# A change to a kernel

A Trainium2 kernel in Tile. Each change is traced through the code before it is run; then its result is given, and at the end why.

## The inputs

From the reference program:

~~~python
kernel_name = 'mk_adaln_attn_ffn_d1_seqx_r8_8ddb86'
~~~

The reference program's inputs, by name, type and shape:

~~~text
x: float32 [4, 256, 256]
fside_BxSxS_0: float32 [4, 256, 256]
cond_512: float32 [4, 64]
L0_cond_w: float32 [256]
L0_cond_u: float32 [256]
L0_attn_W_in: float32 [256, 256]
L0_attn_b_in: float32 [256]
L0_attn_W_gate: float32 [256, 256]
L0_attn_b_gate: float32 [256]
L0_attn_forget_lambda: float32 [256]
L0_cond2_w: float32 [256]
L0_cond2_u: float32 [256]
L0_ffn_w_router: float32 [8, 256]
L0_ffn_wg: float32 [8, 640, 256]
L0_ffn_wu: float32 [8, 640, 256]
L0_ffn_wd: float32 [8, 256, 640]
L0_ffn_sg: float32 [2, 640, 256]
L0_ffn_su: float32 [2, 640, 256]
L0_ffn_sd: float32 [2, 256, 640]
~~~

## The kernel

This version passes the check below.

~~~python
from contextlib import ExitStack
import concourse.bass as bass
import concourse.tile as tile
from concourse import mybir
from concourse.masks import make_identity
from concourse._compat import with_exitstack
F32 = mybir.dt.float32
AF = mybir.ActivationFunctionType
ALU = mybir.AluOpType
AX = mybir.AxisListType
PSUM = bass.MemoryType.PSUM
P = 128
B, T, C, TD = 4, 256, 256, 64
NT = B * T
NC = C // P
TH = 512
NH = NT // TH
BH = TH // T
E, I, NSH = 8, 640, 2
NI = I // P
NTT = NT // P
GU = 2 * NC * I
EXP_MIN = -88.0
W1, U1, B_IN, B_GATE, LAM, W2, U2 = range(7)
@with_exitstack
def adaln_attn_ffn(ctx: ExitStack, tc, xT, sideT, cond, par, wio, wr, wgu, wd, outT):
    nc = tc.nc
    const = ctx.enter_context(tc.tile_pool(name="const", bufs=1))
    keep = ctx.enter_context(tc.tile_pool(name="keep", bufs=1))
    front = ctx.enter_context(tc.tile_pool(name="front", bufs=1))
    small = ctx.enter_context(tc.tile_pool(name="small", bufs=1))
    wpool = ctx.enter_context(tc.tile_pool(name="weights", bufs=3))
    ffn = ctx.enter_context(tc.tile_pool(name="ffn", bufs=3))
    ps_gu = ctx.enter_context(tc.tile_pool(name="ps_gu", bufs=2, space=PSUM))
    ps_acc = ctx.enter_context(tc.tile_pool(name="ps_acc", bufs=1, space=PSUM))
    par_sb = const.tile([P, 7, NC], F32, name="par_sb")
    nc.sync.dma_start(par_sb, par)
    cond_sb = const.tile([P, B, TD], F32, name="cond_sb")
    nc.scalar.dma_start(cond_sb, cond.partition_broadcast(P))
    side = [keep.tile([P, NC, TH], F32, name=f"side{h}") for h in range(NH)]
    xs = [keep.tile([P, NC, TH], F32, name=f"x{h}") for h in range(NH)]
    wio_sb = const.tile([P, 2, NC, C], F32, name="wio_sb")
    wr_sb = const.tile([P, NC, E], F32, name="wr_sb")
    nc.sync.dma_start(side[0], sideT[:, :, 0:TH])
    nc.scalar.dma_start(xs[0], xT[:, :, 0:TH])
    nc.sync.dma_start(wio_sb, wio)
    nc.scalar.dma_start(wr_sb, wr)
    for h in range(1, NH):
        nc.sync.dma_start(side[h], sideT[:, :, bass.ts(h, TH)])
        nc.scalar.dma_start(xs[h], xT[:, :, bass.ts(h, TH)])
    def load_expert(s):
        gu = wpool.tile([P, 2, NC, I], F32, tag="gu", name=f"gu{s}")
        nc.sync.dma_start(gu, wgu[s])
        dn = wpool.tile([P, NI, C], F32, tag="dn", name=f"dn{s}")
        nc.sync.dma_start(dn, wd[s])
        return gu, dn
    ident = const.tile([P, P], F32, name="ident")
    make_identity(nc, ident)
    eps = const.tile([P, 1], F32, name="eps")
    nc.gpsimd.memset(eps, 1e-6)
    earlier = const.tile([P, 1, E, E], F32, name="earlier")
    nc.gpsimd.memset(earlier, 0.0)
    for e in range(1, E):
        nc.gpsimd.memset(earlier[:, :, e, 0:e], 1.0)
    def pcol(j):
        return par_sb[:, j, :]
    def tiny(name, n=NC):
        return small.tile([P, n], F32, name=name)
    tf = tiny("tf", B)
    nc.vector.tensor_reduce(tf, cond_sb, AX.X, ALU.add)
    nc.vector.tensor_scalar(tf, tf, EXP_MIN, None, ALU.max)
    nc.scalar.activation(tf, tf, AF.Exp, scale=-1.0)
    nc.vector.tensor_scalar(tf, tf, 1.0, None, ALU.add)
    nc.vector.reciprocal(tf, tf)
    half_tf = tiny("half_tf", B)
    nc.vector.tensor_scalar(half_tf, tf, 0.5, 0.5, ALU.mult, ALU.add)
    out_tf = const.tile([P, B], F32, name="out_tf")
    nc.vector.tensor_scalar(out_tf, tf, 0.2, 0.8, ALU.mult, ALU.add)
    decays = []
    for n, j in ((1, W1), (2, W2)):
        ew = tiny(f"ew{n}")
        nc.scalar.activation(ew, pcol(j), AF.Exp)
        nc.scalar.activation(ew, ew, AF.Exp, scale=-1.0)
        dec = const.tile([P, NC, B], F32, name=f"decay{n}")
        for c in range(NC):
            nc.vector.tensor_scalar(dec[:, c, :], half_tf, ew[:, c : c + 1], None, ALU.mult)
        decays.append(dec)
    lam = pcol(LAM)
    y = tiny("y")
    nc.vector.tensor_scalar(y, lam, -1.0, None, ALU.mult)
    nc.vector.tensor_tensor(y, y, lam, ALU.min)
    nc.scalar.activation(y, y, AF.Exp)
    s = tiny("s")
    nc.vector.tensor_scalar(s, y, 2.0, None, ALU.add)
    nc.vector.reciprocal(s, s)
    nc.vector.tensor_tensor(s, s, y, ALU.mult)
    s2 = tiny("s2")
    nc.vector.tensor_tensor(s2, s, s, ALU.mult)
    ser = tiny("ser")
    nc.vector.tensor_scalar(ser, s2, 1.0 / 17.0, None, ALU.mult)
    for k in (15, 13, 11, 9, 7, 5, 3):
        nc.vector.scalar_tensor_tensor(ser, ser, 1.0 / k, s2, ALU.add, ALU.mult)
    nc.vector.scalar_tensor_tensor(ser, ser, 1.0, s, ALU.add, ALU.mult)
    relu = tiny("relu")
    nc.vector.tensor_scalar(relu, lam, 0.0, None, ALU.max)
    sp = tiny("sp")
    nc.vector.scalar_tensor_tensor(sp, ser, 2.0, relu, ALU.mult, ALU.add)
    sp8 = const.tile([P, NC], F32, name="sp8")
    nc.vector.tensor_scalar(sp8, sp, -8.0, None, ALU.mult)
    sp4 = const.tile([P, NC], F32, name="sp4")
    nc.vector.tensor_scalar(sp4, sp, -4.0, None, ALU.mult)
    def exps(h):
        ek = front.tile([P, NC, TH], F32, tag="ek", name=f"ek{h}", bufs=2)
        nc.vector.tensor_scalar(ek, side[h], 30.0, None, ALU.min)
        nc.scalar.activation(ek, ek, AF.Exp)
        ekv = front.tile([P, NC, TH], F32, tag="ekv", name=f"ekv{h}", bufs=2)
        nc.gpsimd.tensor_tensor(ekv, ek, side[h], ALU.mult)
        ds = []
        for n, j in ((1, U1), (2, U2)):
            d = front.tile([P, NC, TH], F32, tag=f"d{n}", name=f"d{n}_{h}", bufs=2)
            for c in range(NC):
                nc.vector.tensor_scalar(
                    d[:, c, :], side[h][:, c, :], par_sb[:, j, c : c + 1], 30.0, ALU.add, ALU.min
                )
            nc.scalar.activation(d, d, AF.Exp)
            nc.gpsimd.tensor_tensor(d, d, ek, ALU.subtract)
            dv = front.tile([P, NC, TH], F32, tag=f"dv{n}", name=f"dv{n}_{h}", bufs=2)
            nc.gpsimd.tensor_tensor(dv, d, side[h], ALU.mult)
            ds.append((d, dv))
        return [(ek, ekv, *d) for d in ds]
    def quotient(h, n, ek, ekv, d, dv):
        sums = []
        for name, src, own in (("num", ekv, dv), ("den", ek, d)):
            f = front.tile([P, NC, TH], F32, tag="f" + name, name=f"f{name}{n}_{h}")
            r = front.tile([P, NC, TH], F32, tag="r" + name, name=f"r{name}{n}_{h}")
            for c in range(NC):
                for b in range(BH):
                    bb = h * BH + b
                    a = decays[n - 1][:, c, bb : bb + 1].to_broadcast([P, T])
                    cut = slice(b * T, (b + 1) * T)
                    fwd = src[:, c, cut]
                    nc.vector.tensor_tensor_scan(f[:, c, cut], a, fwd, 0.0, ALU.mult, ALU.add)
                    nc.vector.tensor_tensor_scan(
                        r[:, c, cut][:, ::-1], a, fwd[:, ::-1], 0.0, ALU.mult, ALU.add
                    )
            nc.vector.tensor_tensor(f, f, r, ALU.add)
            nc.vector.tensor_tensor(f, f, own, ALU.add)
            sums.append(f)
        num, den = sums
        nc.vector.tensor_scalar(den, den, 1e-8, None, ALU.max)
        nc.vector.reciprocal(den, den)
        q = front.tile([P, NC, TH], F32, tag=f"q{n}", name=f"q{n}_{h}")
        for b in range(BH):
            bb = h * BH + b
            cut = slice(b * T, (b + 1) * T)
            nc.vector.scalar_tensor_tensor(
                q[:, :, cut], num[:, :, cut], out_tf[:, bb : bb + 1], den[:, :, cut], ALU.mult, ALU.mult
            )
        return q
    def wkv_out(out, r, q, tag):
        sg = front.tile([P, NC, TH], F32, tag="sgr", name=f"sgr{tag}")
        nc.scalar.activation(sg, r, AF.Sigmoid)
        nc.gpsimd.tensor_tensor(out, sg, q, ALU.mult)
    x2 = [keep.tile([P, NC, TH], F32, name=f"x2_{h}") for h in range(NH)]
    xt = [keep.tile([P, NC, TH], F32, name=f"xt_{h}") for h in range(NH)]
    def recurrence(h, q):
        xc = front.tile([P, NC, TH], F32, tag="xc", name=f"xc{h}")
        wkv_out(xc, xs[h], q, f"a{h}")
        gate = front.tile([P, NC, TH], F32, tag="gate", name=f"gate{h}")
        xb = front.tile([P, NC, TH], F32, tag="xb", name=f"xb{h}")
        for which, dst, bias in ((1, gate, B_GATE), (0, xb, B_IN)):
            for m in range(NC):
                pg = ps_gu.tile([P, TH], F32, tag=("pu", "pg")[which], name=f"pio{which}_{h}_{m}")
                for k in range(NC):
                    nc.tensor.matmul(
                        pg, wio_sb[:, which, k, bass.ts(m, P)], xc[:, k, :],
                        start=(k == 0), stop=(k == NC - 1),
                    )
                nc.scalar.activation(dst[:, m, :], pg, AF.Sigmoid, bias=par_sb[:, bias, m : m + 1])
        nc.gpsimd.tensor_tensor(xb, xb, xc, ALU.mult)
        al = front.tile([P, NC, TH], F32, tag="al", name=f"al{h}")
        be = gate
        for m in range(NC):
            nc.scalar.activation(al[:, m, :], gate[:, m, :], AF.Exp, scale=sp8[:, m : m + 1])
        for m in range(NC):
            nc.scalar.activation(be[:, m, :], gate[:, m, :], AF.Tanh, scale=sp4[:, m : m + 1])
        for _ in range(2):
            nc.vector.scalar_tensor_tensor(be, al, 1.0, be, ALU.add, ALU.mult)
        nc.scalar.activation(be, be, AF.Sqrt, bias=eps, scale=-1.0)
        nc.vector.tensor_tensor(xb, xb, be, ALU.mult)
        hs = front.tile([P, NC, TH], F32, tag="sgr", name=f"hs{h}")
        for c in range(NC):
            for b in range(BH):
                cut = slice(b * T, (b + 1) * T)
                nc.vector.tensor_tensor_scan(
                    hs[:, c, cut], al[:, c, cut], xb[:, c, cut], 0.0, ALU.mult, ALU.add
                )
        nc.vector.tensor_tensor(x2[h], xs[h], hs, ALU.add)
    def route():
        pl = ps_gu.tile([P, NTT, E], F32, tag="pg", name="plogits")
        for t in range(NTT):
            h, at = divmod(t * P, TH)
            for k in range(NC):
                nc.tensor.matmul(
                    pl[:, t, :], xt[h][:, k, at : at + P], wr_sb[:, k, :], start=(k == 0), stop=(k == NC - 1)
                )
        sc = small.tile([P, NTT, E], F32, name="scores")
        nc.vector.tensor_scalar(sc, pl, EXP_MIN, None, ALU.max)
        nc.scalar.activation(sc, sc, AF.Exp, scale=-1.0)
        nc.vector.tensor_scalar(sc, sc, 1.0, None, ALU.add)
        nc.vector.reciprocal(sc, sc)
        full = [P, NTT, E, E]
        other = sc.unsqueeze(2).to_broadcast(full)
        mine = sc.unsqueeze(3).to_broadcast(full)
        gt = small.tile(full, F32, name="gt")
        eq = small.tile(full, F32, name="eq")
        nc.vector.tensor_tensor(gt, other, mine, ALU.is_gt)
        nc.vector.tensor_tensor(eq, other, mine, ALU.is_equal)
        nc.vector.tensor_tensor(eq, eq, earlier.to_broadcast(full), ALU.mult)
        nc.vector.tensor_tensor(gt, gt, eq, ALU.add)
        rank = small.tile([P, NTT, E], F32, name="rank")
        nc.vector.tensor_reduce(rank, gt, AX.X, ALU.add)
        comb = small.tile([P, NTT, E], F32, name="comb")
        nc.vector.scalar_tensor_tensor(comb, rank, 1.5, sc, ALU.is_lt, ALU.mult)
        total = small.tile([P, NTT, 1], F32, name="total")
        nc.vector.tensor_reduce(total, comb, AX.X, ALU.add)
        nc.vector.reciprocal(total, total)
        nc.vector.tensor_tensor(comb, comb, total.to_broadcast([P, NTT, E]), ALU.mult)
        return comb
    def spread(comb, e):
        cb = ffn.tile([P, NT], F32, tag="cb", name=f"cb{e}", bufs=2)
        for h in range(NH):
            pt = ps_gu.tile([P, TH], F32, tag=("pg", "pu")[h % 2], name=f"pcb{e}_{h}")
            for j in range(TH // P):
                t = h * (TH // P) + j
                nc.tensor.transpose(
                    pt[:, bass.ts(j, P)], comb[:, t, e : e + 1].to_broadcast([P, P]), ident
                )
            nc.scalar.copy(cb[:, bass.ts(h, TH)], pt)
        return cb
    acc = [
        [ps_acc.tile([P, TH], F32, tag=f"acc{h}_{m}", name=f"acc{h}_{m}") for m in range(NC)]
        for h in range(NH)
    ]
    first, last = (0, 0), (NSH + E - 1, NI - 1)
    def gate_up(s, h, i):
        gu = experts[s][0]
        name = f"{s}_{h}_{i}"
        pg = ps_gu.tile([P, TH], F32, tag="pg", name=f"pg{name}")
        pu = ps_gu.tile([P, TH], F32, tag="pu", name=f"pu{name}")
        for g, ps in ((0, pg), (1, pu)):
            for k in range(NC):
                nc.tensor.matmul(
                    ps, gu[:, g, k, bass.ts(i, P)], xt[h][:, k, :], start=(k == 0), stop=(k == NC - 1)
                )
        sg = ffn.tile([P, TH], F32, tag="sg", name=f"sg{name}")
        nc.scalar.activation(sg, pg, AF.Sigmoid)
        if s >= NSH:
            nc.gpsimd.tensor_tensor(sg, sg, combs[s][:, bass.ts(h, TH)], ALU.mult)
        act = ffn.tile([P, TH], F32, tag="act", name=f"act{name}")
        nc.vector.tensor_tensor(act, pg, sg, ALU.mult)
        nc.vector.tensor_tensor(act, pu, act, ALU.mult)
        return act
    def down(unit, act):
        s, h, i = unit
        for m in range(NC):
            nc.tensor.matmul(
                acc[h][m], experts[s][1][:, i, bass.ts(m, P)], act,
                start=((s, i) == first), stop=((s, i) == last),
            )
        if (s, i) == last:
            for m in range(NC):
                o = ffn.tile([P, TH], F32, tag="out", name=f"out{h}_{m}", bufs=2)
                nc.vector.tensor_tensor(o, acc[h][m], x2[h][:, m, :], ALU.add)
                nc.sync.dma_start(outT[:, m, bass.ts(h, TH)], o)
    pending = []
    def run(s, h):
        for i in range(NI):
            unit = s, h, i
            act = gate_up(*unit)
            if pending:
                down(*pending.pop())
            pending.append((unit, act))
    experts = {s: load_expert(s) for s in range(NSH)}
    combs = {}
    first_wkv, second_wkv = {}, {}
    def begin(h):
        first_wkv[h], second_wkv[h] = exps(h)
    def middle(h):
        recurrence(h, quotient(h, 1, *first_wkv[h]))
    def end(h):
        wkv_out(xt[h], x2[h], quotient(h, 2, *second_wkv[h]), f"b{h}")
    begin(0)
    middle(0)
    end(0)
    begin(1)
    run(0, 0)
    middle(1)
    run(1, 0)
    end(1)
    run(0, 1)
    comb = route()
    run(1, 1)
    for s in range(NSH, NSH + E):
        experts[s] = load_expert(s)
        combs[s] = spread(comb, s - NSH)
        for h in range(NH):
            run(s, h)
    down(*pending.pop())
def kernel(**inputs):
    import numpy as np
    import concourse.bacc as bacc
    from concourse.bass_utils import run_bass_kernel_spmd
    a = {k: np.asarray(v) for k, v in inputs.items()}
    def channels(v):
        return v.transpose(2, 0, 1).reshape(NC, P, NT).transpose(1, 0, 2)
    def contracted(w):
        *lead, m, k = w.shape
        w = np.moveaxis(w.reshape(*lead, m, k // P, P), -1, len(lead))
        return np.moveaxis(w, -1, -2)
    names = ["L0_cond_w", "L0_cond_u", "L0_attn_b_in", "L0_attn_b_gate", "L0_attn_forget_lambda", "L0_cond2_w", "L0_cond2_u"]
    arrays = {
        "xT": channels(a["x"]),
        "sideT": channels(a["fside_BxSxS_0"]),
        "cond": a["cond_512"],
        "par": np.stack([a[n].reshape(NC, P).T for n in names], axis=1),
        "wio": np.stack([contracted(a["L0_attn_W_in"]), contracted(a["L0_attn_W_gate"])], axis=1),
        "wr": contracted(a["L0_ffn_w_router"]),
        "wgu": np.stack(
            [
                contracted(np.concatenate([a["L0_ffn_sg"], a["L0_ffn_wg"]])),
                contracted(np.concatenate([a["L0_ffn_su"], a["L0_ffn_wu"]])),
            ],
            axis=2,
        ),
        "wd": contracted(np.concatenate([a["L0_ffn_sd"], a["L0_ffn_wd"]])),
    }
    arrays = {f"in_{k}": np.ascontiguousarray(v) for k, v in arrays.items()}
    nc = bacc.Bacc("TRN2", target_bir_lowering=False, num_devices=1)
    args = [
        nc.dram_tensor(n, v.shape, mybir.dt.from_np(v.dtype), kind="ExternalInput").ap()
        for n, v in arrays.items()
    ]
    out = nc.dram_tensor("outT", (P, NC, NT), F32, kind="ExternalOutput").ap()
    with tile.TileContext(nc) as tc:
        adaln_attn_ffn(tc, *args, out)
    r = run_bass_kernel_spmd(nc, [arrays], core_ids=[0])
    got = r.results[0]["outT"]
    return np.ascontiguousarray(got.transpose(1, 0, 2).reshape(C, B, T).transpose(1, 2, 0))
~~~

## The check

Each version is built for the chip and then run in the instruction-level simulator with its race detector on. The run must end, and the outputs must be finite and agree with the reference within bounds. A version can fail by a data race, a semaphore race, a deadlock, NaN or inf, wrong values, a read of memory that it has not written, or a refusal by the build. The simulator fills memory that was never written with NaN and refuses most reads of bytes that still belong to an earlier tile. Tile gives a tile its slot at its first write; tiles of one tag take their slots in the order in which the code first writes them, while other ready work may be reordered; a deadlock over slots is found when the kernel is built.

## Change 1, to the kernel above

~~~diff
--- before.py
+++ after.py
@@ -5,55 +5,71 @@
 from concourse.masks import make_identity
 from concourse._compat import with_exitstack
 F32 = mybir.dt.float32
+I32 = mybir.dt.int32
+U32 = mybir.dt.uint32
 AF = mybir.ActivationFunctionType
 ALU = mybir.AluOpType
 AX = mybir.AxisListType
 PSUM = bass.MemoryType.PSUM
+DRAM = bass.MemoryType.DRAM
+PE = mybir.EngineType.PE
 P = 128
 B, T, C, TD = 4, 256, 256, 64
 NT = B * T
 NC = C // P
-TH = 512
-NH = NT // TH
-BH = TH // T
+TB = T // P
 E, I, NSH = 8, 640, 2
 NI = I // P
 NTT = NT // P
 GU = 2 * NC * I
+WX = GU + NI * C
+NS = 2 * NTT + E - 1
+COMB, TOK = C, C + E
+ROW = C + 16
 EXP_MIN = -88.0
 W1, U1, B_IN, B_GATE, LAM, W2, U2 = range(7)
 @with_exitstack
-def adaln_attn_ffn(ctx: ExitStack, tc, xT, sideT, cond, par, wio, wr, wgu, wd, outT):
+def adaln_attn_ffn(ctx: ExitStack, tc, xT, sideT, cond, par, wio, wr, wall, out):
     nc = tc.nc
     const = ctx.enter_context(tc.tile_pool(name="const", bufs=1))
-    keep = ctx.enter_context(tc.tile_pool(name="keep", bufs=1))
-    front = ctx.enter_context(tc.tile_pool(name="front", bufs=1))
+    dram = ctx.enter_context(tc.tile_pool(name="dram", bufs=1, space=DRAM))
     small = ctx.enter_context(tc.tile_pool(name="small", bufs=1))
-    wpool = ctx.enter_context(tc.tile_pool(name="weights", bufs=3))
-    ffn = ctx.enter_context(tc.tile_pool(name="ffn", bufs=3))
-    ps_gu = ctx.enter_context(tc.tile_pool(name="ps_gu", bufs=2, space=PSUM))
-    ps_acc = ctx.enter_context(tc.tile_pool(name="ps_acc", bufs=1, space=PSUM))
+    ps_gu = ctx.enter_context(tc.tile_pool(name="ps_gu", bufs=4, space=PSUM))
+    ps_acc = ctx.enter_context(tc.tile_pool(name="ps_acc", bufs=2, space=PSUM))
+    ps_one = ctx.enter_context(tc.tile_pool(name="ps_one", bufs=2, space=PSUM))
+    early = ctx.enter_context(ExitStack())
+    load = early.enter_context(tc.tile_pool(name="load", bufs=2))
+    keep = early.enter_context(tc.tile_pool(name="keep", bufs=2))
     par_sb = const.tile([P, 7, NC], F32, name="par_sb")
     nc.sync.dma_start(par_sb, par)
     cond_sb = const.tile([P, B, TD], F32, name="cond_sb")
     nc.scalar.dma_start(cond_sb, cond.partition_broadcast(P))
-    side = [keep.tile([P, NC, TH], F32, name=f"side{h}") for h in range(NH)]
-    xs = [keep.tile([P, NC, TH], F32, name=f"x{h}") for h in range(NH)]
     wio_sb = const.tile([P, 2, NC, C], F32, name="wio_sb")
     wr_sb = const.tile([P, NC, E], F32, name="wr_sb")
-    nc.sync.dma_start(side[0], sideT[:, :, 0:TH])
-    nc.scalar.dma_start(xs[0], xT[:, :, 0:TH])
+    side, xs = {}, {}
+    def load_batch(b):
+        side[b] = load.tile([P, NC, T], F32, tag="side", name=f"side{b}")
+        nc.sync.dma_start(side[b], sideT[:, :, bass.ts(b, T)])
+        xs[b] = load.tile([P, NC, T], F32, tag="x", name=f"x{b}")
+        nc.scalar.dma_start(xs[b], xT[:, :, bass.ts(b, T)])
+    load_batch(0)
     nc.sync.dma_start(wio_sb, wio)
+    load_batch(1)
     nc.scalar.dma_start(wr_sb, wr)
-    for h in range(1, NH):
-        nc.sync.dma_start(side[h], sideT[:, :, bass.ts(h, TH)])
-        nc.scalar.dma_start(xs[h], xT[:, :, bass.ts(h, TH)])
-    def load_expert(s):
-        gu = wpool.tile([P, 2, NC, I], F32, tag="gu", name=f"gu{s}")
-        nc.sync.dma_start(gu, wgu[s])
-        dn = wpool.tile([P, NI, C], F32, tag="dn", name=f"dn{s}")
-        nc.sync.dma_start(dn, wd[s])
-        return gu, dn
+    shared = [const.tile([P, WX], F32, name=f"shared{s}") for s in range(NSH)]
+    for s in range(NSH):
+        nc.sync.dma_start(shared[s], wall[s])
+    experts = const.tile([P, E * WX], F32, name="experts")
+    def load_experts(first, last):
+        for e in range(first, last):
+            nc.sync.dma_start(experts[:, bass.ts(e, WX)], wall[NSH + e])
+    FRONT = 3
+    work = [
+        experts[:, (E - FRONT) * WX + k * NC * T : (E - FRONT) * WX + (k + 1) * NC * T].rearrange(
+            "p (c t) -> p c t", c=NC
+        )
+        for k in range(FRONT * WX // (NC * T))
+    ]
     ident = const.tile([P, P], F32, name="ident")
     make_identity(nc, ident)
     eps = const.tile([P, 1], F32, name="eps")
@@ -62,6 +78,26 @@
     nc.gpsimd.memset(earlier, 0.0)
     for e in range(1, E):
         nc.gpsimd.memset(earlier[:, :, e, 0:e], 1.0)
+    ones = const.tile([P, P], F32, name="ones")
+    nc.gpsimd.memset(ones, 1.0)
+    before = const.tile([P, P], F32, name="before")
+    nc.gpsimd.memset(before, 1.0)
+    nc.gpsimd.affine_select(
+        out=before, in_=before, pattern=[[1, P]], compare_op=ALU.is_gt, fill=0.0, base=0, channel_multiplier=-1
+    )
+    steps = const.tile([P, 1, NTT], F32, name="steps")
+    nc.gpsimd.iota(steps, [[0, 1], [P, NTT]], base=0, channel_multiplier=0, allow_small_or_imprecise_dtypes=True)
+    slots = const.tile([P, NS, 1], F32, name="slots")
+    nc.gpsimd.iota(slots, [[1, NS], [0, 1]], base=0, channel_multiplier=0, allow_small_or_imprecise_dtypes=True)
+    numbers = const.tile([P, 1, E], F32, name="numbers")
+    nc.gpsimd.iota(numbers, [[0, 1], [1, E]], base=0, channel_multiplier=0, allow_small_or_imprecise_dtypes=True)
+    rows = dram.tile([NS * P, ROW], F32, name="rows")
+    empty = const.tile([P, ROW], F32, name="empty")
+    nc.gpsimd.memset(empty, 0.0)
+    nc.gpsimd.iota(empty[:, TOK : TOK + 1].bitcast(I32), [[0, 1]], base=NT, channel_multiplier=1)
+    xtok = const.tile([P, NTT, ROW], F32, name="xtok")
+    nc.gpsimd.memset(xtok[:, :, C:], 0.0)
+    nc.gpsimd.iota(xtok[:, :, TOK].bitcast(I32), [[P, NTT]], base=0, channel_multiplier=1)
     def pcol(j):
         return par_sb[:, j, :]
     def tiny(name, n=NC):
@@ -90,223 +126,343 @@
     nc.vector.tensor_scalar(y, lam, -1.0, None, ALU.mult)
     nc.vector.tensor_tensor(y, y, lam, ALU.min)
     nc.scalar.activation(y, y, AF.Exp)
-    s = tiny("s")
-    nc.vector.tensor_scalar(s, y, 2.0, None, ALU.add)
-    nc.vector.reciprocal(s, s)
-    nc.vector.tensor_tensor(s, s, y, ALU.mult)
-    s2 = tiny("s2")
-    nc.vector.tensor_tensor(s2, s, s, ALU.mult)
-    ser = tiny("ser")
-    nc.vector.tensor_scalar(ser, s2, 1.0 / 17.0, None, ALU.mult)
-    for k in (15, 13, 11, 9, 7, 5, 3):
-        nc.vector.scalar_tensor_tensor(ser, ser, 1.0 / k, s2, ALU.add, ALU.mult)
-    nc.vector.scalar_tensor_tensor(ser, ser, 1.0, s, ALU.add, ALU.mult)
-    relu = tiny("relu")
-    nc.vector.tensor_scalar(relu, lam, 0.0, None, ALU.max)
-    sp = tiny("sp")
-    nc.vector.scalar_tensor_tensor(sp, ser, 2.0, relu, ALU.mult, ALU.add)
     sp8 = const.tile([P, NC], F32, name="sp8")
-    nc.vector.tensor_scalar(sp8, sp, -8.0, None, ALU.mult)
     sp4 = const.tile([P, NC], F32, name="sp4")
-    nc.vector.tensor_scalar(sp4, sp, -4.0, None, ALU.mult)
-    def exps(h):
-        ek = front.tile([P, NC, TH], F32, tag="ek", name=f"ek{h}", bufs=2)
-        nc.vector.tensor_scalar(ek, side[h], 30.0, None, ALU.min)
+    def softplus():
+        s = tiny("s")
+        nc.vector.tensor_scalar(s, y, 2.0, None, ALU.add)
+        nc.vector.reciprocal(s, s)
+        nc.vector.tensor_tensor(s, s, y, ALU.mult)
+        s2 = tiny("s2")
+        nc.vector.tensor_tensor(s2, s, s, ALU.mult)
+        ser = tiny("ser")
+        nc.vector.tensor_scalar(ser, s2, 1.0 / 17.0, None, ALU.mult)
+        for k in (15, 13, 11, 9, 7, 5, 3):
+            nc.vector.scalar_tensor_tensor(ser, ser, 1.0 / k, s2, ALU.add, ALU.mult)
+        nc.vector.scalar_tensor_tensor(ser, ser, 1.0, s, ALU.add, ALU.mult)
+        relu = tiny("relu")
+        nc.vector.tensor_scalar(relu, lam, 0.0, None, ALU.max)
+        sp = tiny("sp")
+        nc.vector.scalar_tensor_tensor(sp, ser, 2.0, relu, ALU.mult, ALU.add)
+        nc.vector.tensor_scalar(sp8, sp, -8.0, None, ALU.mult)
+        nc.vector.tensor_scalar(sp4, sp, -4.0, None, ALU.mult)
+    spare = list(work)
+    pairs = {n: [spare.pop(0) for _ in range(2)] for n in ("ek", "ekv", "d1", "d2", "dv1", "dv2")}
+    rev = {n: spare.pop(0) for n in ("num", "den")}
+    fwd = {(i, n): spare.pop(0) for i, n in ((1, "num"), (2, "num"), (0, "den"))}
+    xc, gate, xb, al = (spare.pop(0) for _ in range(4))
+    hs = fwd[0, "den"]
+    for r in rev.values():
+        nc.gpsimd.memset(r[:, :, T - 1 : T], 0.0)
+    def exps(b):
+        v = side[b]
+        ek, ekv = pairs["ek"][b % 2], pairs["ekv"][b % 2]
+        nc.gpsimd.tensor_scalar(ek, v, 30.0, None, ALU.min)
         nc.scalar.activation(ek, ek, AF.Exp)
-        ekv = front.tile([P, NC, TH], F32, tag="ekv", name=f"ekv{h}", bufs=2)
-        nc.gpsimd.tensor_tensor(ekv, ek, side[h], ALU.mult)
-        ds = []
+        nc.gpsimd.tensor_tensor(ekv, ek, v, ALU.mult)
         for n, j in ((1, U1), (2, U2)):
-            d = front.tile([P, NC, TH], F32, tag=f"d{n}", name=f"d{n}_{h}", bufs=2)
+            d, dv = pairs[f"d{n}"][b % 2], pairs[f"dv{n}"][b % 2]
             for c in range(NC):
-                nc.vector.tensor_scalar(
-                    d[:, c, :], side[h][:, c, :], par_sb[:, j, c : c + 1], 30.0, ALU.add, ALU.min
+                nc.gpsimd.tensor_scalar(d[:, c, :], v[:, c, :], par_sb[:, j, c : c + 1], 30.0, ALU.add, ALU.min)
+            nc.scalar.activation(d, d, AF.Exp)
+            nc.gpsimd.tensor_tensor(dv, d, v, ALU.mult)
+    def quotient(b, n):
+        sums = {}
+        for name, src, own in (
+            ("den", pairs["ek"][b % 2], pairs[f"d{n}"][b % 2]),
+            ("num", pairs["ekv"][b % 2], pairs[f"dv{n}"][b % 2]),
+        ):
+            f = fwd[n if name == "num" else 0, name]
+            r = rev[name]
+            for c in range(NC):
+                a = decays[n - 1][:, c, b : b + 1].to_broadcast([P, T - 1])
+                nc.vector.tensor_tensor_scan(
+                    r[:, c, 0 : T - 1][:, ::-1], src[:, c, 1:T][:, ::-1], a, 0.0, ALU.add, ALU.mult
                 )
-            nc.scalar.activation(d, d, AF.Exp)
-            nc.gpsimd.tensor_tensor(d, d, ek, ALU.subtract)
-            dv = front.tile([P, NC, TH], F32, tag=f"dv{n}", name=f"dv{n}_{h}", bufs=2)
-            nc.gpsimd.tensor_tensor(dv, d, side[h], ALU.mult)
-            ds.append((d, dv))
-        return [(ek, ekv, *d) for d in ds]
-    def quotient(h, n, ek, ekv, d, dv):
-        sums = []
-        for name, src, own in (("num", ekv, dv), ("den", ek, d)):
-            f = front.tile([P, NC, TH], F32, tag="f" + name, name=f"f{name}{n}_{h}")
-            r = front.tile([P, NC, TH], F32, tag="r" + name, name=f"r{name}{n}_{h}")
+            nc.gpsimd.tensor_tensor(own, own, r, ALU.add)
             for c in range(NC):
-                for b in range(BH):
-                    bb = h * BH + b
-                    a = decays[n - 1][:, c, bb : bb + 1].to_broadcast([P, T])
-                    cut = slice(b * T, (b + 1) * T)
-                    fwd = src[:, c, cut]
-                    nc.vector.tensor_tensor_scan(f[:, c, cut], a, fwd, 0.0, ALU.mult, ALU.add)
-                    nc.vector.tensor_tensor_scan(
-                        r[:, c, cut][:, ::-1], a, fwd[:, ::-1], 0.0, ALU.mult, ALU.add
-                    )
-            nc.vector.tensor_tensor(f, f, r, ALU.add)
+                a = decays[n - 1][:, c, b : b + 1].to_broadcast([P, T])
+                nc.vector.tensor_tensor_scan(f[:, c, :], a, src[:, c, :], 0.0, ALU.mult, ALU.add)
+            sums[name] = f, own
+            yield
+        for name in ("den", "num"):
+            f, own = sums[name]
             nc.vector.tensor_tensor(f, f, own, ALU.add)
-            sums.append(f)
-        num, den = sums
+        num, den = sums["num"][0], sums["den"][0]
         nc.vector.tensor_scalar(den, den, 1e-8, None, ALU.max)
+        yield
         nc.vector.reciprocal(den, den)
-        q = front.tile([P, NC, TH], F32, tag=f"q{n}", name=f"q{n}_{h}")
-        for b in range(BH):
-            bb = h * BH + b
-            cut = slice(b * T, (b + 1) * T)
-            nc.vector.scalar_tensor_tensor(
-                q[:, :, cut], num[:, :, cut], out_tf[:, bb : bb + 1], den[:, :, cut], ALU.mult, ALU.mult
-            )
-        return q
-    def wkv_out(out, r, q, tag):
-        sg = front.tile([P, NC, TH], F32, tag="sgr", name=f"sgr{tag}")
-        nc.scalar.activation(sg, r, AF.Sigmoid)
-        nc.gpsimd.tensor_tensor(out, sg, q, ALU.mult)
-    x2 = [keep.tile([P, NC, TH], F32, name=f"x2_{h}") for h in range(NH)]
-    xt = [keep.tile([P, NC, TH], F32, name=f"xt_{h}") for h in range(NH)]
-    def recurrence(h, q):
-        xc = front.tile([P, NC, TH], F32, tag="xc", name=f"xc{h}")
-        wkv_out(xc, xs[h], q, f"a{h}")
-        gate = front.tile([P, NC, TH], F32, tag="gate", name=f"gate{h}")
-        xb = front.tile([P, NC, TH], F32, tag="xb", name=f"xb{h}")
+        yield
+        nc.vector.scalar_tensor_tensor(num, num, out_tf[:, b : b + 1], den, ALU.mult, ALU.mult)
+    x2, xt = {}, {}
+    def gates(b):
+        nc.scalar.activation(xc, xs[b], AF.Sigmoid)
+        nc.gpsimd.tensor_tensor(xc, xc, fwd[1, "num"], ALU.mult)
         for which, dst, bias in ((1, gate, B_GATE), (0, xb, B_IN)):
+            pio = ps_one.tile([P, NC, T], F32, tag="one", name=f"pio{which}_{b}")
             for m in range(NC):
-                pg = ps_gu.tile([P, TH], F32, tag=("pu", "pg")[which], name=f"pio{which}_{h}_{m}")
                 for k in range(NC):
                     nc.tensor.matmul(
-                        pg, wio_sb[:, which, k, bass.ts(m, P)], xc[:, k, :],
+                        pio[:, m, :], wio_sb[:, which, k, bass.ts(m, P)], xc[:, k, :],
                         start=(k == 0), stop=(k == NC - 1),
                     )
-                nc.scalar.activation(dst[:, m, :], pg, AF.Sigmoid, bias=par_sb[:, bias, m : m + 1])
+            for m in range(NC):
+                nc.scalar.activation(dst[:, m, :], pio[:, m, :], AF.Sigmoid, bias=par_sb[:, bias, m : m + 1])
         nc.gpsimd.tensor_tensor(xb, xb, xc, ALU.mult)
-        al = front.tile([P, NC, TH], F32, tag="al", name=f"al{h}")
-        be = gate
         for m in range(NC):
             nc.scalar.activation(al[:, m, :], gate[:, m, :], AF.Exp, scale=sp8[:, m : m + 1])
         for m in range(NC):
-            nc.scalar.activation(be[:, m, :], gate[:, m, :], AF.Tanh, scale=sp4[:, m : m + 1])
-        for _ in range(2):
-            nc.vector.scalar_tensor_tensor(be, al, 1.0, be, ALU.add, ALU.mult)
-        nc.scalar.activation(be, be, AF.Sqrt, bias=eps, scale=-1.0)
-        nc.vector.tensor_tensor(xb, xb, be, ALU.mult)
-        hs = front.tile([P, NC, TH], F32, tag="sgr", name=f"hs{h}")
+            nc.scalar.activation(gate[:, m, :], gate[:, m, :], AF.Tanh, scale=sp4[:, m : m + 1])
+        nc.scalar.activation(xc, al, AF.Square, bias=1.0)
+        nc.gpsimd.tensor_tensor(gate, gate, xc, ALU.mult)
+        nc.scalar.activation(gate, gate, AF.Sqrt, bias=eps, scale=-1.0)
+    def recurrence(b):
+        nc.vector.tensor_tensor(xb, xb, gate, ALU.mult)
         for c in range(NC):
-            for b in range(BH):
-                cut = slice(b * T, (b + 1) * T)
-                nc.vector.tensor_tensor_scan(
-                    hs[:, c, cut], al[:, c, cut], xb[:, c, cut], 0.0, ALU.mult, ALU.add
-                )
-        nc.vector.tensor_tensor(x2[h], xs[h], hs, ALU.add)
-    def route():
-        pl = ps_gu.tile([P, NTT, E], F32, tag="pg", name="plogits")
-        for t in range(NTT):
-            h, at = divmod(t * P, TH)
+            nc.vector.tensor_tensor_scan(hs[:, c, :], al[:, c, :], xb[:, c, :], 0.0, ALU.mult, ALU.add)
+        x2[b] = keep.tile([P, NC, T], F32, tag="x2", name=f"x2_{b}")
+        nc.vector.tensor_tensor(x2[b], xs[b], hs, ALU.add)
+        xt[b] = keep.tile([P, NC, T], F32, tag="xt", name=f"xt_{b}")
+        nc.scalar.activation(xt[b], x2[b], AF.Sigmoid)
+        nc.gpsimd.tensor_tensor(xt[b], xt[b], fwd[2, "num"], ALU.mult)
+    full = [P, TB, E, E]
+    ranks = const.tile([P, NTT, E], F32, name="ranks")
+    upto = const.tile([P, NTT + 1, E], F32, name="upto")
+    nc.gpsimd.memset(upto[:, 0, :], 0.0)
+    chosen = const.tile([P, NTT, E], F32, name="chosen")
+    def route(b):
+        pl = ps_one.tile([P, TB, E], F32, tag="one", name=f"plogits{b}")
+        for j in range(TB):
             for k in range(NC):
                 nc.tensor.matmul(
-                    pl[:, t, :], xt[h][:, k, at : at + P], wr_sb[:, k, :], start=(k == 0), stop=(k == NC - 1)
+                    pl[:, j, :], xt[b][:, k, bass.ts(j, P)], wr_sb[:, k, :], start=(k == 0), stop=(k == NC - 1)
                 )
-        sc = small.tile([P, NTT, E], F32, name="scores")
+        at = slice(b * TB, (b + 1) * TB)
+        sc = small.tile([P, TB, E], F32, tag="scores", name=f"scores{b}")
         nc.vector.tensor_scalar(sc, pl, EXP_MIN, None, ALU.max)
         nc.scalar.activation(sc, sc, AF.Exp, scale=-1.0)
         nc.vector.tensor_scalar(sc, sc, 1.0, None, ALU.add)
         nc.vector.reciprocal(sc, sc)
-        full = [P, NTT, E, E]
         other = sc.unsqueeze(2).to_broadcast(full)
         mine = sc.unsqueeze(3).to_broadcast(full)
-        gt = small.tile(full, F32, name="gt")
-        eq = small.tile(full, F32, name="eq")
+        gt = small.tile(full, F32, tag="gt", name=f"gt{b}")
+        eq = small.tile(full, F32, tag="eq", name=f"eq{b}")
         nc.vector.tensor_tensor(gt, other, mine, ALU.is_gt)
         nc.vector.tensor_tensor(eq, other, mine, ALU.is_equal)
         nc.vector.tensor_tensor(eq, eq, earlier.to_broadcast(full), ALU.mult)
         nc.vector.tensor_tensor(gt, gt, eq, ALU.add)
-        rank = small.tile([P, NTT, E], F32, name="rank")
+        rank = ranks[:, at, :]
         nc.vector.tensor_reduce(rank, gt, AX.X, ALU.add)
-        comb = small.tile([P, NTT, E], F32, name="comb")
+        comb = small.tile([P, TB, E], F32, tag="comb", name=f"comb{b}")
         nc.vector.scalar_tensor_tensor(comb, rank, 1.5, sc, ALU.is_lt, ALU.mult)
-        total = small.tile([P, NTT, 1], F32, name="total")
+        total = small.tile([P, TB, 1], F32, tag="total", name=f"total{b}")
         nc.vector.tensor_reduce(total, comb, AX.X, ALU.add)
         nc.vector.reciprocal(total, total)
-        nc.vector.tensor_tensor(comb, comb, total.to_broadcast([P, NTT, E]), ALU.mult)
-        return comb
-    def spread(comb, e):
-        cb = ffn.tile([P, NT], F32, tag="cb", name=f"cb{e}", bufs=2)
-        for h in range(NH):
-            pt = ps_gu.tile([P, TH], F32, tag=("pg", "pu")[h % 2], name=f"pcb{e}_{h}")
-            for j in range(TH // P):
-                t = h * (TH // P) + j
-                nc.tensor.transpose(
-                    pt[:, bass.ts(j, P)], comb[:, t, e : e + 1].to_broadcast([P, P]), ident
+        nc.vector.tensor_tensor(
+            xtok[:, at, COMB : COMB + E], comb, total.to_broadcast([P, TB, E]), ALU.mult
+        )
+        nc.vector.tensor_scalar(chosen[:, at, :], rank, 1.5, None, ALU.is_lt)
+        for t in range(b * TB, (b + 1) * TB):
+            nc.vector.tensor_tensor(upto[:, t + 1, :], upto[:, t, :], chosen[:, t, :], ALU.add)
+    def token_rows(b):
+        at = slice(b * TB, (b + 1) * TB)
+        px = ps_one.tile([P, TB, C], F32, tag="one", name=f"pxt{b}")
+        for j in range(TB):
+            for k in range(NC):
+                nc.tensor.transpose(px[:, j, bass.ts(k, P)], xt[b][:, k, bass.ts(j, P)], ident)
+        nc.scalar.copy(xtok[:, at, 0:C], px)
+        pb = ps_one.tile([P, TB, C], F32, tag="one", name=f"px2{b}")
+        for j in range(TB):
+            for k in range(NC):
+                nc.tensor.transpose(pb[:, j, bass.ts(k, P)], x2[b][:, k, bass.ts(j, P)], ident)
+        base = keep.tile([P, TB, C], F32, tag="base", name=f"base{b}")
+        nc.scalar.copy(base, pb)
+        return base
+    def shared_units(b):
+        acc = [ps_acc.tile([P, C], F32, tag="acc", name=f"acc{b}_{j}") for j in range(TB)]
+        pending = []
+        def down():
+            if pending:
+                s, i, act = pending.pop()
+                for j in range(TB):
+                    nc.tensor.matmul(
+                        acc[j], act[:, bass.ts(j, P)], shared[s][:, GU + i * C : GU + (i + 1) * C],
+                        start=((s, i) == (0, 0)), stop=((s, i) == (NSH - 1, NI - 1)),
+                    )
+        for s in range(NSH):
+            gu = shared[s][:, 0:GU].rearrange("p (g k i) -> p g k i", g=2, k=NC)
+            for i in range(NI):
+                ps = ps_gu.tile([P, 2, T], F32, tag="gu", name=f"psh{b}_{s}_{i}")
+                for g in range(2):
+                    for k in range(NC):
+                        nc.tensor.matmul(
+                            ps[:, g, :], gu[:, g, k, bass.ts(i, P)], xt[b][:, k, :],
+                            start=(k == 0), stop=(k == NC - 1),
+                        )
+                act = keep.tile([P, T], F32, tag="act", name=f"act{b}_{s}_{i}", bufs=3)
+                nc.scalar.activation(act, ps[:, 0, :], AF.Silu)
+                nc.vector.tensor_tensor(act, ps[:, 1, :], act, ALU.mult)
+                down()
+                pending.append((s, i, act))
+                yield
+        down()
+        base = bases[b]
+        for j in range(TB):
+            nc.vector.tensor_tensor(base[:, j, :], acc[j], base[:, j, :], ALU.add)
+        nc.sync.dma_start(out[b * T : (b + 1) * T, :].rearrange("(j p) c -> p j c", p=P), base)
+    bases = {}
+    where = const.tile([P, 2, NTT], I32, name="where")
+    mine = const.tile([P, NS, E], F32, name="mine")
+    eid = const.tile([P, NS], I32, name="eid")
+    def places():
+        pp = ps_one.tile([P, NTT + 1, E], F32, tag="one", name="pplaces")
+        nc.tensor.matmul(pp, ones, upto, start=True, stop=False)
+        nc.tensor.matmul(pp[:, 0:NTT, :], before, chosen, start=False, stop=True, skip_group_check=True)
+        count = small.tile([P, E], F32, name="count")
+        nc.vector.tensor_copy(count, pp[:, NTT, :])
+        more = small.tile([P, E, NTT], F32, name="more")
+        nc.vector.tensor_tensor(
+            more, count.unsqueeze(2).to_broadcast([P, E, NTT]), steps.to_broadcast([P, E, NTT]), ALU.is_gt
+        )
+        used = small.tile([P, 1, E], F32, name="used")
+        nc.vector.tensor_reduce(used[:, 0, :], more, AX.X, ALU.add)
+        lower = small.tile([P, E, E], F32, name="lower")
+        nc.vector.tensor_tensor(lower, earlier[:, 0, :, :], used.to_broadcast([P, E, E]), ALU.mult)
+        begin = small.tile([P, 1, E], F32, name="begin")
+        nc.vector.tensor_reduce(begin[:, 0, :], lower, AX.X, ALU.add)
+        place = small.tile([P, NTT, E], F32, name="place")
+        nc.vector.scalar_tensor_tensor(
+            place, begin.to_broadcast([P, NTT, E]), float(P), pp[:, 0:NTT, :], ALU.mult, ALU.add
+        )
+        for k in range(2):
+            own = small.tile([P, NTT, E], F32, tag="own", name=f"own{k}", bufs=2)
+            nc.vector.scalar_tensor_tensor(own, ranks, float(k), place, ALU.is_equal, ALU.mult)
+            flat = small.tile([P, NTT], F32, tag="flat", name=f"flat{k}", bufs=2)
+            nc.vector.tensor_reduce(flat, own, AX.X, ALU.add)
+            nc.vector.tensor_copy(where[:, k, :], flat)
+        end = small.tile([P, 1, E], F32, name="end")
+        nc.vector.tensor_tensor(end, begin, used, ALU.add)
+        ge = small.tile([P, NS, E], F32, name="ge")
+        all_ = [P, NS, E]
+        nc.vector.tensor_tensor(mine, slots.to_broadcast(all_), begin.to_broadcast(all_), ALU.is_ge)
+        nc.vector.tensor_tensor(ge, slots.to_broadcast(all_), end.to_broadcast(all_), ALU.is_lt)
+        nc.vector.tensor_tensor(mine, mine, ge, ALU.mult)
+        nc.vector.tensor_tensor(ge, mine, numbers.to_broadcast(all_), ALU.mult)
+        number = small.tile([P, NS], F32, name="number")
+        nc.vector.tensor_reduce(number, ge, AX.X, ALU.add)
+        nc.vector.tensor_copy(eid, number)
+    def scatter():
+        done = []
+        for t in range(NTT):
+            for k in range(2):
+                i = nc.gpsimd.indirect_dma_start(
+                    out=rows[:, :],
+                    out_offset=bass.IndirectOffsetOnAxis(ap=where[:, k, t : t + 1].bitcast(U32), axis=0),
+                    in_=xtok[:, t, :],
+                    in_offset=None,
+                    bounds_check=NS * P - 1,
+                    oob_is_err=False,
                 )
-            nc.scalar.copy(cb[:, bass.ts(h, TH)], pt)
-        return cb
-    acc = [
-        [ps_acc.tile([P, TH], F32, tag=f"acc{h}_{m}", name=f"acc{h}_{m}") for m in range(NC)]
-        for h in range(NH)
-    ]
-    first, last = (0, 0), (NSH + E - 1, NI - 1)
-    def gate_up(s, h, i):
-        gu = experts[s][0]
-        name = f"{s}_{h}_{i}"
-        pg = ps_gu.tile([P, TH], F32, tag="pg", name=f"pg{name}")
-        pu = ps_gu.tile([P, TH], F32, tag="pu", name=f"pu{name}")
-        for g, ps in ((0, pg), (1, pu)):
-            for k in range(NC):
-                nc.tensor.matmul(
-                    ps, gu[:, g, k, bass.ts(i, P)], xt[h][:, k, :], start=(k == 0), stop=(k == NC - 1)
-                )
-        sg = ffn.tile([P, TH], F32, tag="sg", name=f"sg{name}")
-        nc.scalar.activation(sg, pg, AF.Sigmoid)
-        if s >= NSH:
-            nc.gpsimd.tensor_tensor(sg, sg, combs[s][:, bass.ts(h, TH)], ALU.mult)
-        act = ffn.tile([P, TH], F32, tag="act", name=f"act{name}")
-        nc.vector.tensor_tensor(act, pg, sg, ALU.mult)
-        nc.vector.tensor_tensor(act, pu, act, ALU.mult)
-        return act
-    def down(unit, act):
-        s, h, i = unit
-        for m in range(NC):
-            nc.tensor.matmul(
-                acc[h][m], experts[s][1][:, i, bass.ts(m, P)], act,
-                start=((s, i) == first), stop=((s, i) == last),
-            )
-        if (s, i) == last:
-            for m in range(NC):
-                o = ffn.tile([P, TH], F32, tag="out", name=f"out{h}_{m}", bufs=2)
-                nc.vector.tensor_tensor(o, acc[h][m], x2[h][:, m, :], ALU.add)
-                nc.sync.dma_start(outT[:, m, bass.ts(h, TH)], o)
-    pending = []
-    def run(s, h):
+                tc.declare_no_dep(i.ins, group="scatter", reason="distinct rows")
+                tc.add_to_no_dep_group("scatter", i.ins)
+    def slot(s):
+        e = nc.values_load(
+            eid[0:1, s : s + 1], engines=[PE], min_val=0, max_val=E - 1,
+            skip_runtime_bounds_check_because="a sum of one-hot numbers below E",
+        )
+        xr = ffn.tile([P, ROW], F32, tag="xr", name=f"xr{s}", bufs=3)
+        nc.sync.dma_start(xr, rows[bass.ts(s, P), :])
+        px = ps_one.tile([P, NC, P], F32, tag="one", name=f"pxg{s}")
+        for k in range(NC):
+            nc.tensor.transpose(px[:, k, :], xr[:, bass.ts(k, P)], ident)
+        xg = ffn.tile([P, NC, P], F32, tag="xg", name=f"xg{s}", bufs=2)
+        nc.scalar.copy(xg, px)
+        share = ffn.tile([P, E], F32, tag="share", name=f"share{s}", bufs=2)
+        nc.vector.tensor_tensor(share, xr[:, COMB : COMB + E], mine[:, s, :], ALU.mult)
+        w = ffn.tile([P, 1], F32, tag="w", name=f"w{s}", bufs=2)
+        nc.vector.tensor_reduce(w, share, AX.X, ALU.add)
+        def weights(at, n):
+            return experts[:, bass.ds(e * WX + at, n)]
+        acts = []
+        for i0 in range(0, NI, 2):
+            n = min(2, NI - i0) * P
+            ps = ps_gu.tile([P, 2, 2 * P], F32, tag="gu", name=f"psl{s}_{i0}")
+            for g in range(2):
+                for k in range(NC):
+                    nc.tensor.matmul(
+                        ps[:, g, 0:n], xg[:, k, :], weights((g * NC + k) * I + i0 * P, n),
+                        start=(k == 0), stop=(k == NC - 1),
+                    )
+            act = ffn.tile([P, 2 * P], F32, tag="gact", name=f"gact{s}_{i0}", bufs=6)
+            nc.scalar.activation(act[:, 0:n], ps[:, 0, 0:n], AF.Silu)
+            nc.vector.tensor_tensor(act[:, 0:n], ps[:, 1, 0:n], act[:, 0:n], ALU.mult)
+            acts.append((act, i0, n // P))
+        yield
+        columns = []
+        for act, i0, n in acts:
+            pa = ps_one.tile([P, 2, P], F32, tag="one", name=f"pact{s}_{i0}")
+            for i in range(n):
+                nc.tensor.transpose(pa[:, i, :], act[:, bass.ts(i, P)], ident)
+            ta = ffn.tile([P, 2, P], F32, tag="ta", name=f"ta{s}_{i0}", bufs=4)
+            nc.vector.tensor_copy(ta[:, 0:n, :], pa[:, 0:n, :])
+            columns += [ta[:, i, :] for i in range(n)]
+        py = ps_acc.tile([P, C], F32, tag="acc", name=f"py{s}")
         for i in range(NI):
-            unit = s, h, i
-            act = gate_up(*unit)
-            if pending:
-                down(*pending.pop())
-            pending.append((unit, act))
-    experts = {s: load_expert(s) for s in range(NSH)}
-    combs = {}
-    first_wkv, second_wkv = {}, {}
-    def begin(h):
-        first_wkv[h], second_wkv[h] = exps(h)
-    def middle(h):
-        recurrence(h, quotient(h, 1, *first_wkv[h]))
-    def end(h):
-        wkv_out(xt[h], x2[h], quotient(h, 2, *second_wkv[h]), f"b{h}")
-    begin(0)
-    middle(0)
-    end(0)
-    begin(1)
-    run(0, 0)
-    middle(1)
-    run(1, 0)
-    end(1)
-    run(0, 1)
-    comb = route()
-    run(1, 1)
-    for s in range(NSH, NSH + E):
-        experts[s] = load_expert(s)
-        combs[s] = spread(comb, s - NSH)
-        for h in range(NH):
-            run(s, h)
-    down(*pending.pop())
+            nc.tensor.matmul(py, columns[i], weights(GU + i * C, C), start=(i == 0), stop=(i == NI - 1))
+        ys = ffn.tile([P, C], F32, tag="ys", name=f"ys{s}", bufs=2)
+        nc.vector.tensor_scalar(ys, py, w, None, ALU.mult)
+        nc.gpsimd.indirect_dma_start(
+            out=out[:, :],
+            out_offset=bass.IndirectOffsetOnAxis(ap=xr[:, TOK : TOK + 1].bitcast(U32), axis=0),
+            in_=ys,
+            in_offset=None,
+            bounds_check=NT + P - 1,
+            oob_is_err=True,
+            compute_op=ALU.add,
+        )
+    def first_part(b):
+        yield from quotient(b, 1)
+        gates(b)
+        if b + 1 < B:
+            exps(b + 1)
+        if b == 0:
+            softplus()
+        yield
+        yield from quotient(b, 2)
+        yield
+        recurrence(b)
+        if b + 2 < B:
+            load_batch(b + 2)
+        yield
+        route(b)
+        bases[b] = token_rows(b)
+    exps(0)
+    for _ in first_part(0):
+        pass
+    nc.sync.dma_start(rows[:, :].rearrange("(s p) r -> p s r", p=P), empty.unsqueeze(1).to_broadcast([P, NS, ROW]))
+    nc.sync.dma_start(out[NT : NT + P, :], empty[:, 0:C])
+    load_experts(0, E - FRONT)
+    for b in range(B):
+        units = shared_units(b)
+        if b + 1 < B:
+            for _ in first_part(b + 1):
+                next(units, None)
+        else:
+            load_experts(E - FRONT, E)
+            places()
+            scatter()
+        for _ in units:
+            pass
+    early.close()
+    ffn = ctx.enter_context(tc.tile_pool(name="ffn", bufs=2, reuse_waits="tile"))
+    late = None
+    for s in range(NS):
+        parts = slot(s)
+        next(parts)
+        if late is not None:
+            next(late, None)
+        late = parts
+    next(late, None)
 def kernel(**inputs):
     import numpy as np
     import concourse.bacc as bacc
@@ -318,6 +474,8 @@
         *lead, m, k = w.shape
         w = np.moveaxis(w.reshape(*lead, m, k // P, P), -1, len(lead))
         return np.moveaxis(w, -1, -2)
+    def flat(w):
+        return w.reshape(NSH + E, P, -1)
     names = ["L0_cond_w", "L0_cond_u", "L0_attn_b_in", "L0_attn_b_gate", "L0_attn_forget_lambda", "L0_cond2_w", "L0_cond2_u"]
     arrays = {
         "xT": channels(a["x"]),
@@ -326,14 +484,14 @@
         "par": np.stack([a[n].reshape(NC, P).T for n in names], axis=1),
         "wio": np.stack([contracted(a["L0_attn_W_in"]), contracted(a["L0_attn_W_gate"])], axis=1),
         "wr": contracted(a["L0_ffn_w_router"]),
-        "wgu": np.stack(
+        "wall": np.concatenate(
             [
-                contracted(np.concatenate([a["L0_ffn_sg"], a["L0_ffn_wg"]])),
-                contracted(np.concatenate([a["L0_ffn_su"], a["L0_ffn_wu"]])),
+                flat(contracted(np.concatenate([a["L0_ffn_sg"], a["L0_ffn_wg"]]))),
+                flat(contracted(np.concatenate([a["L0_ffn_su"], a["L0_ffn_wu"]]))),
+                flat(contracted(np.concatenate([a["L0_ffn_sd"], a["L0_ffn_wd"]]))),
             ],
             axis=2,
         ),
-        "wd": contracted(np.concatenate([a["L0_ffn_sd"], a["L0_ffn_wd"]])),
     }
     arrays = {f"in_{k}": np.ascontiguousarray(v) for k, v in arrays.items()}
     nc = bacc.Bacc("TRN2", target_bir_lowering=False, num_devices=1)
@@ -341,9 +499,9 @@
         nc.dram_tensor(n, v.shape, mybir.dt.from_np(v.dtype), kind="ExternalInput").ap()
         for n, v in arrays.items()
     ]
-    out = nc.dram_tensor("outT", (P, NC, NT), F32, kind="ExternalOutput").ap()
+    out = nc.dram_tensor("outT", (NT + P, C), F32, kind="ExternalOutput").ap()
     with tile.TileContext(nc) as tc:
         adaln_attn_ffn(tc, *args, out)
     r = run_bass_kernel_spmd(nc, [arrays], core_ids=[0])
     got = r.results[0]["outT"]
-    return np.ascontiguousarray(got.transpose(1, 0, 2).reshape(C, B, T).transpose(1, 2, 0))
+    return np.ascontiguousarray(got[:NT].reshape(B, T, C))
~~~

### Trace

1. The diff in order.
 - Constants: TH, NH and BH go. WX = 2560 + 1280 = 3840, NS = 23 and ROW = 272 arrive.
 - Pools: `dram` at 1 buf, `load` and `keep` at 2 bufs; PSUM `ps_gu` 4, `ps_acc` 2, `ps_one` 2.
 - Loads: per-batch `side`/`x`, `shared{s}`, one resident `experts` tile, and `work` views carved from its last three experts.
 - New constants: `ones`, `before`, `steps`, `slots`, `numbers`, `rows`, `empty`, `xtok`.
 - `sp8`/`sp4` are still allocated, but the chain that fills them moves into `softplus()`.
 - `exps`, `quotient`, `gates` and `recurrence` work on fixed views.
 - `route` works per batch. `token_rows`, `shared_units`, `places`, `scatter` and `slot` are new, as is the driver. The output becomes token rows plus 128 spare rows.

2. PSUM. `ps_gu` has one tag "gu" at 4 bufs, where [P,2,256] fp32 is 2048 bytes, one bank. "acc" takes 2 banks and "one" takes 2 banks (its largest tile is [P,2,256], 2 KiB). The sum is 8 of 8, so it fits.

3. SBUF. `experts` is 8 x 15360 = 122880 bytes and `shared` is 30720. `xtok` is 8704, `wio_sb` 4096, `empty` 1088 and `cond_sb` 1024; the remaining constants come to about 4 KB, so about 172.5 KB in all. `small` is about 4 KB, `load` 8192, and `keep` 3 x 4096 + 3072 = 15360. The total is about 200 KB against about 212992 bytes, which leaves more than 5 KiB. The late `ffn` pool needs about 17.8 KB and `early.close()` gives back 23.5 KB.

4. Do the `work` views suffice? 3 x 3840 / 512 gives 22 views. The pops are 12 (pairs), 2 (rev), 3 (fwd) and 4 (xc, gate, xb, al), 21 in all. `load_experts(0, E - FRONT)` writes experts 0 to 4 and the views begin at expert 5, so they are disjoint. Experts 5 to 7 are loaded at b = 3, after `first_part(3)` has been written out. They share the tile `experts`, so Tile records the write after the reads.

5. Is the reverse scan right? `r[:, c, 0:T-1][:, ::-1]` takes (src + state) * a. At t = 254, r = src[255] * a. At t = 100, r = (src[101] + r[101]) * a. At t = 0 it ends with src[1]. Column 255 comes from the `memset(r[:, :, T - 1 : T], 0.0)`. This excludes the own term. The old form counted `ek` twice and subtracted it once from `d`, so the sum is unchanged. `own` is altered in place, but `d1` and `d2` are separate and `dv` was formed earlier in `exps`.

6. Batch buffers. `exps(b + 1)` reads side[b+1]. At b = 0 that is batch 1, loaded at the start. At b = 1 it is batch 2, loaded by `load_batch(2)` inside `first_part(0)`. At b = 2 it is batch 3, loaded in `first_part(1)`. `load_batch(b + 2)` takes over the slot of xs[b], whose last reader, `x2[b] = xs[b] + hs`, stands just before it. No slot cycle appears here.

7. Who writes `sp8` and `sp4`, now that the chain has moved? The writers are `nc.vector.tensor_scalar(sp8, sp, -8.0, None, ALU.mult)` and its `sp4` twin, both inside `softplus()`. Its only call is in `first_part`: `yield from quotient(b, 1)`, then `gates(b)`, then `exps(b + 1)`, then `if b == 0: softplus()`.
 The readers are in `gates`: `activation(al[:, m, :], gate[:, m, :], AF.Exp, scale=sp8[:, m : m + 1])`, and the Tanh with `scale=sp4[...]`.
 `gates` holds no `yield`, so its call emits every instruction at once. The first trip, `for _ in first_part(0)`, writes out the four yields of quotient(0, 1), then gates(0) with both scale reads, and only then the writers.

8. Could scheduling close this? Tile derives its dependencies from the access history in the order the code is traced. When the Exp of gates(0) is traced, `sp8` has no earlier writer, so no read-after-write edge exists. The later `tensor_scalar(sp8, ...)` becomes a write after that read and must wait for it. Reordering therefore cannot put the write first; the recorded edge forbids it. Also, a tile gets its slot at its first write, so at this read `sp8` does not yet own bytes.
 Does anything else fill them? No memset or DMA names either tile, and the former inline code ahead of `exps` is removed. Batches 1 to 3 would find them filled, batch 0 would not. The read is of memory nobody has written, on every schedule.

9. The tail of the new path. NS: the sum of ceil(n_e/128) with total 2048 is at most 16 + 7 = 23, so slots 0 to 22 are enough. `rows` is first filled by the `empty` broadcast, with token field NT + p, so unused lanes add into the 128 spare output rows, distinct within one DMA. The Trainium skill warns that a destination index must not repeat inside one indirect DMA. Within a slot all rows belong to one expert and a token picks an expert once, so indices are unique. The accumulate DMAs of successive slots touch the same `out` and keep Tile's ordering; only the scatter into `rows` is declared free, and its rows are distinct.

10. `places`: `ones` x `upto` opens the bank with `start=True` on all 72 columns. `before` x `chosen` then adds on columns 0 to 63 with `start=False`. By the Trainium skill's PSUM page the bits are set there, so it accumulates. Column block 8 holds the counts. `upto[:, 0, :]` is memset and blocks 1 to 8 come from `route`.

11. GpSimd operands: the new gpsimd `tensor_scalar`/`tensor_tensor` calls in `exps`, `quotient` and `gates` touch SBUF only. PSUM is read by ScalarE and VectorE. `tensor_tensor(act, ps[:, 1], act)` has one PSUM input, as required.

12. `shared_units(b)`: 10 yields, then the closing adds. `first_part(b + 1)` yields 4 + 1 + 4 + 1 + 1 = 11 times, so the eleventh `next` reaches the closing lines, and `bases[b]` was set by then. The three "act" buffers cover a pending depth of one.

13. Weighing. The arithmetic, slots, banks and routing close. The early read of `sp8` and `sp4` in gates(0) does not, and it is certain rather than a matter of timing. It comes before the expert phase and before any value could be compared. Forecast: the run or build stops on a read of a tile that was never written; the NaN that would follow is the consequence, not the first finding.

Verdict before the run: it reads memory that it has not written, or goes out of bounds (chance of passing: 3 in 100).

### Result

The version read memory that it had not written, or went out of bounds.

~~~text
RuntimeError: Attempt to read data for sbuf tensor sp8_159 (id: 35) accessed memory that's uninitialized
~~~

## Trying a fix

Step 7 found this fault: the message's `sp8_159` is the tile `sp8`, read as the Exp scale in `gates(0)` before `softplus()` is traced. `sp4` has the same slip in the Tanh. The single `softplus()` call must precede `gates(b)`, which cures both tiles.

~~~diff
--- before.py
+++ after.py
@@ -423,9 +423,9 @@
     def first_part(b):
         yield from quotient(b, 1)
+        if b == 0:
+            softplus()
         gates(b)
         if b + 1 < B:
             exps(b + 1)
-        if b == 0:
-            softplus()
         yield
         yield from quotient(b, 2)
~~~

Both scale tiles are now written before their first reads, so Tile records read-after-write edges. The chain needs only `y` and `lam`, both ready by then, and it adds no tile, bank or yield, so the space totals stay. The remaining risk is a fault in the routed path that the early stop hid: the dynamic expert slices, the scatter or the accumulating output writes. Their counts and indices close on paper, so a pass is likely. Chance of passing: 88 in 100.

The patched version stopped with an error in the simulator.

~~~text
RuntimeError: Attempt to read from psum tensor pplaces_973 but that data is in the middle of an accumulation group. 
~~~

### A second try, on top of the first

The first cause was right: the read of `sp8` is gone, and a fault that it hid now shows. The message names `pplaces_973`, the tile `pp`. Change 1 opens it with `ones` x `upto` over 9 x 8 = 72 columns and `stop=False`. The only matmul with `stop=True`, `before` x `chosen`, names columns 0 to 63. `nc.vector.tensor_copy(count, pp[:, NTT, :])` reads columns 64 to 71 of `pp`, whose group is still open by the message; it is likely the refused read. `skip_group_check=True` does not close that block. A repair can close every column before it is read. Two groups do so: two matmuls over the same 64 columns, then a complete one for the counts. The unequal ranges go, and the skip with them. Other printed groups open and close equal ranges.

~~~diff
--- before.py
+++ after.py
@@ -317,6 +317,7 @@
     def places():
         pp = ps_one.tile([P, NTT + 1, E], F32, tag="one", name="pplaces")
-        nc.tensor.matmul(pp, ones, upto, start=True, stop=False)
-        nc.tensor.matmul(pp[:, 0:NTT, :], before, chosen, start=False, stop=True, skip_group_check=True)
+        nc.tensor.matmul(pp[:, 0:NTT, :], ones, upto[:, 0:NTT, :], start=True, stop=False)
+        nc.tensor.matmul(pp[:, 0:NTT, :], before, chosen, start=False, stop=True)
+        nc.tensor.matmul(pp[:, NTT, :], ones, upto[:, NTT, :], start=True, stop=True)
         count = small.tile([P, E], F32, name="count")
         nc.vector.tensor_copy(count, pp[:, NTT, :])
~~~

Each column block is now opened and closed over one range, and the count matmul starts only after the 64-column sum is complete, so its start clears written-bits without losing data. `gates` and `route` already place finished groups side by side in one bank. The cost is one small matmul and no space. The scatter, the dynamic expert slices and the accumulating output DMAs come later and may still hide a fault. Chance of passing: 83 in 100.

The patched version passed the check.

The run confirms that both orders hold in the simulator: `sp8` and `sp4` are filled before `gates(0)`, and each block of `pp` is closed before VectorE reads it. It was not run on a chip. The patch cures both faults and keeps the expert routing. It gives up the late place of `softplus()` behind `exps(1)` and adds one matmul. No run tested dropping `skip_group_check` alone, so that part is not proven by itself.

## Why change 1 failed

Two rules decide the case, and both come from the messages and the check. An activation's read of a scale that was never written is refused. So is a read of PSUM columns whose accumulation group is still open. The original kernel filled both scale tiles inline before `exps` was even defined, and its printed matmul groups started and stopped over one range.

For the first fault a chip would be harmed, though not run: by the code, batch 0 would take leftover SBUF bytes as its decay scales, spoiling `al` and `gate`, then `x2[0]` and its output rows. Batches 1 to 3 would read the written values. The second is a fault of group bookkeeping. The Trainium skill's PSUM page says that the last-matmul flag has no observable effect on trn2 and that a synchronised read inside a group is allowed, so the counts would be expected to come out right there. The second patch therefore meets the simulator's group rule and is not expected to change a value on a chip.

The trace in hindsight. The forecast was right for the first stop. Step 7 decided it by placing the reads in `gates(0)` ahead of the call to `softplus()`, and step 8 closed off rescue by reordering. The trace did not foresee the second stop: step 10 followed the values and written-bits of `pp`, which hold, but not whether the columns that VectorE reads had been closed, so step 13's count of what closes was too generous. Recounted: 22 views against 21 pops, 10 yields against 11, 23 slots and 8 PSUM banks all hold. The patched version's pass bears out the sum in `pp`, the scatter and the accumulating DMAs in the simulator. Step 9's "keep Tile's ordering" still rests on the builder's handling of those DMAs and not on a printed line.

To carry over. When inline set-up is moved into a function or generator, find its first call in emitted order and check that it precedes the first reader on the first trip, since later trips hide the omission. For a matmul group, check that a stop has closed each column before it is read, as well as the sums.
